# A change to a kernel

A Trainium2 kernel in raw Bass. Each change is traced through the code before it is run; then its result is given, and at the end why.

## The inputs

The reference program's inputs, by name, type and shape:

~~~text
x: float32 [3125, 256]
src: int32 [53125]
dst: int32 [53125]
edge_attr_128: float32 [53125, 128]
L0_gnn_W0: float32 [512, 406]
L0_gnn_b0: float32 [406]
L0_gnn_W1: float32 [406, 323]
L0_gnn_b1: float32 [323]
L0_gnn_W2: float32 [323, 256]
L0_gnn_b2: float32 [256]
L0_gnn_Wg: float32 [128, 256]
L1_gnn_W1: float32 [256, 256]
L1_gnn_b1: float32 [256]
L1_gnn_W2: float32 [256, 256]
L1_gnn_b2: float32 [256]
L2_gnn_W1l: float32 [256, 256]
L2_gnn_b1l: float32 [256]
L2_gnn_W1r: float32 [256, 256]
L2_gnn_W2l: float32 [256, 256]
L2_gnn_b2l: float32 [256]
L2_gnn_W2r: float32 [256, 256]
L2_gnn_W3l: float32 [256, 256]
L2_gnn_b3l: float32 [256]
L2_gnn_W3r: float32 [256, 256]
L3_gnn_W: float32 [256, 256]
L3_gnn_b: float32 [256]
~~~

## The kernel

This version passes the check below. Parts that the changes do not touch are left out, as marked.

~~~python
import math
from contextlib import ExitStack
import concourse.bass as bass
from concourse import mybir
F32 = mybir.dt.float32
F32R = mybir.dt.float32r
BF16 = mybir.dt.bfloat16
I32 = mybir.dt.int32
ALU = mybir.AluOpType
ACT = mybir.ActivationFunctionType
P = 128
NODES = 3125
T = 25
NP = P * T
D = 256
KD = D // P
# ... lines 17 to 19 left out
EP = G * GC * C
# ... lines 21 to 24 left out
LOW = slice(2 * H1R, H1Q)
H2, H2T, H2P = 324, 3, 108
SW = D + 1
MW = D + 2
B = 5
TB = T // B
BW = TB * P
NW = BW // 2
SLOTS = 11
EXACT = 256
OB = 16
ON = G * GC // OB
BK = T * B
RW = D + 4
NST = 544
# ... lines 40 to 46 stand in the diff
    if not (isinstance(value, int) and value <= 0):
        eng.wait_ge(sem, value)
class Chain:
    def __init__(self, eng, sem):
        self.eng, self.sem, self.base, self.n = eng, sem, 0, 0
    def start(self, base):
        self.base, self.n = base, 0
    def link(self, ins):
        self.note(ins)
        self.settle()
    def note(self, ins):
        self.n += 1
        ins.then_inc(self.sem, 1)
# ... lines 60 to 63 left out
def build(nc, xT, x, src_col, dst_col, edge_T, W0, b0, W1, b1, W2b, Wg, gW, gb1, gb2, Wl, bl, Wr, W3, b3, out):
    ctx = ExitStack()
    with ctx:
        def sb(name, shape, dt=F32, c=ctx):
            return c.enter_context(nc.sbuf_tensor(name, shape, dt))
        def sem(name, c=ctx):
            return c.enter_context(nc.semaphore(name))
# ... lines 71 to 79 left out
        bank = ctx.enter_context(nc.psum_tensor("bank", [P, 8 * 512], F32))
        psum = [bank[:, i * 512:(i + 1) * 512] for i in range(8)]
# ... lines 82 to 84 left out
        inv_src = sb("inv_src", [P, T])
        inv_dst = sb("inv_dst", [P, T])
        dinv = sb("dinv", [P, T])
        R_buf = sb("R_buf", [P, T * D])
        R = R_buf[:].rearrange("p (a c) -> p a c", a=T)
        T_buf = sb("T_buf", [P, 2 * KD * BW])
# ... lines 91 to 99 stand in the diff
            def esem(name):
                return sem(name, ec)
            edge_i = esb("edge_i", [P, 2, G * GC], I32)
            meta = esb("meta", [P, G * GC, 4])
            bucket_b = esb("bucket_b", [P, G * GC], BF16)
            p_b, a_b = esb("p_b", [P, G * GC], BF16), esb("a_b", [P, G * GC], BF16)
# ... lines 106 to 113 left out
            with ExitStack() as sc:
                def ssb(name, shape, dt=F32):
                    return sb(name, shape, dt, sc)
                def ssem(name):
                    return sem(name, sc)
                oh_s, oh_d = ssb("oh_s", [P, 4, OB, T], BF16), ssb("oh_d", [P, 4, OB, B], BF16)
                src_b, block_b = (ssb(n, [P, G * GC], BF16) for n in ("src_b", "block_b"))
                found = ssb("found", [T, GC, B])
                spread = ssb("spread", [T, GC, T, B])
                s_spread = ssem("s_spread")
                w0, w0h, w0l = (ssb(n, [P, 2 * KD, H1]) for n in ("w0", "w0h", "w0l"))
                xh, xl = (ssb(n, [P, 3, KD, P]) for n in ("xh", "xl"))
                s_w0h, s_w0l, s_xh, s_xl = (ssem(n) for n in ("s_w0h", "s_w0l", "s_xh", "s_xl"))
                b0_b = ssb("b0_b", [P, H1])
                xt = ssb("xt", [P, TB, KD, P])
                p_out = ssb("p_out", [P, TB, H1])
                q_out = ssb("q_out", [P, TB, H1])
                xf, qf, rf, mf = (ssb(n, [P, 2, G * GC]) for n in ("xf", "qf", "rf", "mf"))
                qi = ssb("qi", [P, 2, G * GC], I32)
                block_f, bucket_f, local = (ssb(n, [P, G * GC]) for n in ("block_f", "bucket_f", "local"))
                iota_s = ssb("iota_s", [P, NST])
                ones_f = ssb("ones_f", [P, P])
                tot4, base4 = ssb("tot4", [P, GC, BK]), ssb("base4", [P, GC, BK])
                tot, full, part, steps_r = (ssb(n, [P, BK]) for n in ("tot", "full", "part", "steps_r"))
                full_i = ssb("full_i", [P, BK], I32)
                totT, stepsT, jumpT = (ssb(n, [P, P]) for n in ("totT", "stepsT", "jumpT"))
                endT = ssb("endT", [P, 1])
                turned = ssb("turned", [P, 5])
# ... lines 142 to 149 stand in the diff
                s_ohv, s_tot = ssem("s_ohv"), ssem("s_tot")
                s_pq, s_pe, s_qe = ssem("s_pq"), ssem("s_pe"), ssem("s_qe")
                s_rows, s_turn, s_cols, s_sums, s_pre = (ssem(n) for n in ("s_rows", "s_turn", "s_cols", "s_sums", "s_pre"))
                s_tab, s_tev, s_base = ssem("s_tab"), ssem("s_tev"), ssem("s_base")
                s_xt = [ssem(f"s_xt{j}") for j in range(TB)]
                s_out = [ssem(f"s_out{j}") for j in range(TB)]
# ... lines 156 to 162 left out
                def _(sp):
# ... lines 164 to 167 left out
                    def load(n, j):
                        sp.dma_start(xt[:, j], xT_v[:, :, n * P:(n + 1) * P]).then_inc(s_xt[j], 16)
                    for j in range(TB):
                        load(j, j)
                    for n in range(T):
# ... lines 173 to 177 left out
                        if n + TB < T:
                            sp.wait_ge(s_xl, n + 1)
                            load(n + TB, j)
# ... lines 181 to 183 left out
                def _(pe):
                    pe.wait_ge(s_w0l, 1)
                    pe.wait_ge(s_cg, 5)
                    def totals(n):
                        pe.wait_ge(s_ohv, n + 1)
                        for slot in (n % 2, 2 + n % 2):
                            for c in range(OB):
                                at = c % GC * B
                                mm = pe.matmul(psum[7][0:T, at:at + B], oh_s[:, slot, c], oh_d[:, slot, c],
                                               start=(n == 0 and slot == 0 and c == 0),
                                               stop=(n == HN - 1 and slot >= 2 and c >= OB - GC),
                                               skip_group_check=True)
                        mm.then_inc(s_tot, 1)
                    def table(k):
                        what, half = k // 2, k % 2
                        wait(pe, s_tev, k)
                        cols = slice(half * NH, (half + 1) * NH)
                        lhs = [ones_f[0:BK - 1, :], jumpT[0:BK, 0:1], sign[0:BK - 1, 0:1]][what]
                        rows, used = (P if what == 0 else 1), (BK if what == 1 else BK - 1)
                        pe.matmul(psum[7][0:rows, 0:NH], lhs, ended[0:used, cols], start=True, stop=True,
                                  skip_group_check=True).then_inc(s_tab, 1)
                    for n in range(T):
# ... lines 206 to 220 left out
                        if n == AT_ROWS:
                            pe.wait_ge(s_spread, 1)
                            pe.matmul(psum[6][:, 0:GC * BK], ones_f[0:T, :], spread[:].rearrange("p c a b -> p (c a b)"),
                                      start=True, stop=True, skip_group_check=True).then_inc(s_tot, 1)
                        if n == AT_COLS:
                            pe.wait_ge(s_rows, 1)
                            pe.transpose(psum[7][0:BK, 0:P], tot[:], ident[:])
                            pe.transpose(psum[7][0:BK, P:2 * P], steps_r[:], ident[:]).then_inc(s_turn, 1)
                        if n == AT_SUMS:
# ... lines 230 to 234 left out
                            pe.matmul(psum[7][:, P:P + BK], stepsT[0:BK, :], upper[0:BK, 0:BK],
                                      start=True, stop=True, skip_group_check=True).then_inc(s_sums, 1)
                        if n >= AT_TAB:
                            if n == AT_TAB:
                                pe.wait_ge(s_pre, 1)
                                pe.matmul(psum[6][:, 0:GC * BK], ident[:], base4[:].rearrange("p c b -> p (c b)"),
                                          start=True, stop=False, skip_group_check=True).then_inc(s_base, 1)
# ... lines 242 to 246 left out
                def _(act):
# ... lines 248 to 253 left out
                    def round_x(n):
# ... lines 255 to 257 left out
                        act.copy(xh[:, n % 3].bitcast(F32R), xt[:, n % TB]).then_inc(s_xh, 1)
                    act.wait_ge(s_w, 32)
                    act.copy(w0h[:].bitcast(F32R), w0[:]).then_inc(s_w0h, 1)
                    round_x(0)
                    round_x(1)
                    for n in range(T):
# ... lines 264 to 268 left out
                        act.copy(p_out[:, j], psum[2 * (n % 3)][:, 0:H1]).then_inc(s_pe, 1)
                        if n == TB:
                            act.wait_ge(s_wl, 7 * 16)
                            act.copy(w1h[:, 0:H1F].bitcast(F32R), w1[:, 0:H1F]).then_inc(s_hi, 1)
                            act.copy(w1h[0:H1Q, H1F].bitcast(F32R), w1[0:H1Q, H1F]).then_inc(s_hi, 1)
                            act.copy(w2h[:].bitcast(F32R), w2[:]).then_inc(s_hi, 1)
                @block.gpsimd
                def _(pool):
                    pool.iota(iota[:], [[1, BW]], base=0, channel_multiplier=0,
# ... lines 278 to 285 left out
                    pool.iota(iota_s[:], [[1, NST]], base=0, channel_multiplier=0,
# ... lines 287 to 292 left out
                                           ).then_inc(s_xl, 1)
                    pool.wait_ge(s_cg, 7)
                    pool.wait_ge(s_xl, T)
                @block.vector
                def _(v):
                    ch = Chain(v, s_cd)
                    v.memset(ones_b[:], 1.0)
# ... lines 300 to 308 stand in the diff
                    ch.note(v.tensor_copy(iota_b[:], iota[:, 0:P]))
                    v.tensor_copy(before_b[:], upper[:])
                    v.tensor_scalar(rest_b[:], upper[:], -1.0, 1.0, ALU.mult, ALU.add)
                    for j, every in enumerate((slice(B - 1, BK - 1, 2 * B), slice(2 * B - 1, BK - 1, 2 * B),
                                               slice(0, BK - 1, 3), slice(1, BK - 1, 3), slice(2, BK - 1, 3))):
                        ch.note(v.tensor_reduce(turned[:, j:j + 1], ident[:, every], mybir.AxisListType.X, ALU.add))
# ... lines 315 to 321 stand in the diff
                    v.wait_ge(s_w0h, 1)
                    v.tensor_tensor(w0l[:].bitcast(F32R), w0[:], w0h[:], ALU.subtract).then_inc(s_w0l, 1)
                    ch.link(v.scalar_tensor_tensor(rf[:], qf[:], -float(T), xf[:], ALU.mult, ALU.add))
                    ch.link(v.tensor_scalar(mf[:], rf[:], float(T), None, ALU.is_ge))
                    ch.link(v.tensor_tensor(qf[:], qf[:], mf[:], ALU.add))
                    ch.link(v.scalar_tensor_tensor(rf[:], mf[:], -float(T), rf[:], ALU.mult, ALU.add))
                    ch.link(v.tensor_scalar(mf[:], rf[:], 0.0, None, ALU.is_lt))
                    ch.link(v.tensor_tensor(qf[:], qf[:], mf[:], ALU.subtract))
                    ch.link(v.scalar_tensor_tensor(rf[:], mf[:], float(T), rf[:], ALU.mult, ALU.add))
# ... lines 331 to 338 left out
                    ch.link(v.tensor_scalar(block_f[:], a_d, float(TB), None, ALU.is_ge))
                    for k in range(2, B):
                        ch.link(v.scalar_tensor_tensor(block_f[:], a_d, float(TB * k), block_f[:], ALU.is_ge, ALU.add))
                    shifted(1)
                    ch.link(v.scalar_tensor_tensor(bucket_f[:], a_s, float(B), block_f[:], ALU.mult, ALU.add))
                    ch.note(v.tensor_copy(src_b[:], a_s))
                    ch.note(v.tensor_copy(block_b[:], block_f[:]))
# ... lines 346 to 349 left out
                    def record():
                        flat_meta = lambda k: meta[:, :, k:k + 1].rearrange("p n o -> p (n o)")
                        ch.note(v.tensor_copy(p_b[:], p_d))
                        ch.note(v.tensor_copy(a_b[:], a_d))
                        ch.note(v.scalar_tensor_tensor(flat_meta(1), bucket_f[:], float(P), p_s, ALU.mult, ALU.add))
                        ch.link(v.scalar_tensor_tensor(local[:], a_d, float(P), p_d, ALU.mult, ALU.add))
                        ch.note(v.scalar_tensor_tensor(flat_meta(2), block_f[:], -float(BW), local[:],
                                                       ALU.mult, ALU.add))
                    def spread_out():
# ... lines 359 to 361 left out
                        v.tensor_tensor(spread[:], found[:].unsqueeze(2).broadcast_to(shape),
                                        ident[0:T, 0:T].unsqueeze(1).unsqueeze(3).broadcast_to(shape), ALU.mult
                                        ).then_inc(s_spread, 1)
                    def weights_low(step):
                        v.wait_ge(s_hi, 3)
                        mid = slice(H1R, 2 * H1R)
# ... lines 368 to 373 left out
                    def bucket_rows():
                        v.wait_ge(s_tot, HN + 1)
                        ch.link(v.tensor_copy(tot4[:].rearrange("p c b -> p (c b)"), psum[6][:, 0:GC * BK]))
                        ch.link(v.tensor_reduce(tot[:], tot4[:].rearrange("p c b -> p b c"),
                                                mybir.AxisListType.X, ALU.add))
                        ch.link(v.tensor_scalar(part[:], tot[:], 1.0 / C, None, ALU.mult))
# ... lines 380 to 385 left out
                    def bucket_columns():
                        v.wait_ge(s_turn, 1)
                        ch.note(v.tensor_copy(totT[0:BK], psum[7][0:BK, 0:P]))
                        ch.link(v.tensor_copy(stepsT[0:BK], psum[7][0:BK, P:2 * P]))
                        v.scalar_tensor_tensor(jumpT[0:BK], stepsT[0:BK], -float(C), totT[0:BK], ALU.mult, ALU.add
                                               ).then_inc(s_cols, 1)
                    def bucket_sums():
                        v.wait_ge(s_sums, 1)
                        ch.link(v.tensor_tensor(endT[0:BK], psum[7][0:BK, 3 * P:3 * P + 1], stepsT[0:BK, 0:1], ALU.add))
                        ch.note(v.tensor_scalar(ended[0:BK], iota_s[0:BK], endT[0:BK], None, ALU.is_ge))
                        ch.link(v.tensor_tensor(ends[0:1, :, 0:B],
                                                psum[7][0:1, P:P + BK].rearrange("p (a b) -> p a b", b=B),
                                                steps_r[0:1].rearrange("p (a b) -> p a b", b=B), ALU.add))
                        ch.note(v.memset(ends[0:1, T - 1, B - 1:B], NST))
                        ch.link(v.tensor_copy(base4[:, 0], psum[7][:, 0:BK]))
# ... lines 401 to 404 left out
                    def table(k):
                        what, half = k // 2, k % 2
                        cols = slice(half * NH, (half + 1) * NH)
                        got = psum[7][0:1, 0:NH]
                        v.wait_ge(s_tab, k + 1)
                        if what == 0:
                            ch.note(v.tensor_tensor(marked[0:1, cols], got, fours[0:1, cols], ALU.mult))
                            v.tensor_scalar(first_key[:, cols], psum[7][:, 0:NH], float(P), None, ALU.mult
                                            ).then_inc(s_tev, 1)
                            ch.settle()
                            at = slice(half * NH // 4, (half + 1) * NH // 4)
                            ch.link(v.tensor_reduce(words_f[0:1, at],
                                                    marked[0:1, cols].rearrange("p (k u) -> p k u", u=4),
                                                    mybir.AxisListType.X, ALU.add))
                            ch.note(v.tensor_copy(turn_words[0:1, at], words_f[0:1, at]))
                        elif what == 1:
                            v.scalar_tensor_tensor(row_f[0:1, cols], iota_s[0:1, cols], float(C), got,
                                                   ALU.mult, ALU.add).then_inc(s_tev, 1)
# ... lines 423 to 435 stand in the diff
                        if 0 <= m < HN:
                            wait(v, s_tot, m - 1)
                            for q in range(2):
                                at = slice((2 * m + q) * OB, (2 * m + q + 1) * OB)
                                for hot, width, of in ((oh_s, T, src_b), (oh_d, B, block_b)):
                                    last = v.tensor_tensor(hot[:, 2 * q + m % 2],
                                                           iota_b[:, 0:width].unsqueeze(1).broadcast_to([P, OB, width]),
                                                           of[:, at].unsqueeze(2).broadcast_to([P, OB, width]),
# ... lines 444 to 468 left out
            gidx = esb("gidx", [P, 2, 2, GC], I32)
            eT = esb("eT", [P, 2, GC * C])
            rows_out = esb("rows_out", [P, 2, GC, RW])
            sidx = esb("sidx", [P, 2, GC], I32)
            in_bucket = esb("in_bucket", [P, 2, GC, BK], BF16)
            in_p = esb("in_p", [P, 2, GC, P], BF16)
            in_a = esb("in_a", [P, 2, GC, T], BF16)
            ranked = esb("ranked", [P, GC, BK])
# ... lines 477 to 482 left out
            s_hot, s_rank, s_took, s_next, s_place = (esem(n) for n in ("s_hot", "s_rank", "s_took", "s_next", "s_place"))
# ... lines 484 to 487 left out
            class Turn:
                def __init__(self, it, a):
                    self.it, self.a = it, a
                def group(self, k):
                    return 2 * self.it + (self.a + k)
# ... lines 493 to 508 left out
            def _(sp):
                sp.dma_start(msgs[EP:EP + P, :], inert[:]).then_inc(s_in, 16)
                def body(t):
                    j, z = t.group(0), t.slot(0)
                    wait(sp, s_L2, (j - 1) * GC)
                    sp.dma_start(eT[:, z], edge_T[:, bass.ds(j * (GC * C), GC * C)]).then_inc(s_eT[z], 16)
# ... lines 515 to 517 left out
            def _(pool):
# ... lines 519 to 528 left out
                def body(t):
                    if t.has(-2) and t.has(1):
                        pool.wait_ge(s_L2, t.group(-2) * GC + 3)
                    if t.has(3):
                        pool.wait_ge(s_idx, t.group(3) + 1)
                        wait(pool, s_add, (t.group(3) - 1) * GC)
                        stand_alone(pool, s_up)
                        for c in range(GC):
                            gather(t, c, p_tab, 0, p_in)
                    if t.has(0):
                        pool.wait_ge(s_L1, H2T * t.group(0) + 1)
                        stand_alone(pool, s_up)
                    if t.has(3):
                        for c in range(GC):
                            gather(t, c, q_tab, 1, q_in)
                    ending = isinstance(t.it, int) and t.group(0) >= G
                    if t.has(-2):
                        pool.wait_ge(s_place, t.group(-2) + 1)
                        if not ending:
                            if t.has(-1):
                                pool.wait_ge(s_L2, t.group(-1) * GC + 1)
                            pool.wait_ge(s_msg, (t.group(-2) + 1) * GC)
                            stand_alone(pool, s_up)
                        for c in range(GC):
                            if ending:
                                pool.wait_ge(s_msg, t.group(-2) * GC + c + 1)
                                stand_alone(pool, s_up)
                            scatter(t, c)
# ... lines 557 to 561 left out
            def _(pe):
# ... lines 563 to 576 left out
                def first(t, m):
# ... lines 578 to 583 left out
                    cols = slice(m * H2P, (m + 1) * H2P)
# ... lines 585 to 606 left out
                def places_before(t):
# ... lines 608 to 610 left out
                    pe.wait_ge(s_hot, j + 1)
                    add_to_ranks(t, before_b).then_inc(s_rank, 1)
                def places_after(t):
# ... lines 614 to 616 left out
                    if t.has(0):
                        pe.wait_ge(s_hot, j + 2)
                    at = isinstance(j, int)
# ... lines 620 to 624 left out
                def body(t):
                    transposes(t, 0)
                    transposes(t, 1)
                    first(t, 0)
                    places_before(t)
                    transposes(t, 2)
                    first(t, 1)
                    transposes(t, 3)
                    second(t, 0)
                    second(t, 1)
                    first(t, 2)
                    second(t, 2)
                    second(t, 3)
                    places_after(t)
                edge_loop(pe, body, -1, 3, G - 1, G + 1)
            @blk.scalar
            def _(act):
# ... lines 642 to 654 left out
                def second_tanh(t, m):
# ... lines 656 to 658 left out
                    rows = H2P - 1 if m == H2T - 1 else H2P
# ... lines 660 to 663 left out
                    act.activation(hidden2h[0:rows, z, m].bitcast(F32R), src, ACT.Tanh,
                                   bias=b1c[0:rows, m:m + 1]).then_inc(s_hi2, 1)
                    act.wait_ge(s_hi2, H2T * j + m + 1)
                    act.activation(src, src, ACT.Tanh, bias=b1c[0:rows, m:m + 1]).then_inc(s_th2, 1)
                def gate_out(t, c):
# ... lines 669 to 673 left out
                    act.copy(gate[:, c], bO[c % 2][:, D:2 * D]).then_inc(s_gt, 1)
                def body(t):
                    first_tanh(t, 0)
                    first_tanh(t, 1)
                    second_tanh(t, 0)
                    first_tanh(t, 2)
                    second_tanh(t, 1)
                    first_tanh(t, 3)
                    gate_out(t, 0)
                    gate_out(t, 1)
                    second_tanh(t, 2)
                    gate_out(t, 2)
                    gate_out(t, 3)
                edge_loop(act, body, -1, 3, G - 1, G + 1)
            @blk.vector
            def _(v):
                ch = Chain(v, s_vc)
                def table_rows(z, g):
                    at = bass.ds(g * GC, GC)
                    v.tensor_copy(gidx[:, z], edge_i[:, :, at]).then_inc(s_idx, 1)
# ... lines 694 to 732 left out
                def one_hots(t):
# ... lines 734 to 736 left out
                    at = bass.ds(j * GC, GC)
# ... lines 738 to 741 left out
                    v.tensor_tensor(in_bucket[:, z], count_to[:, 0:BK].unsqueeze(1).broadcast_to([P, GC, BK]),
                                    bucket_b[:, at].unsqueeze(2).broadcast_to([P, GC, BK]), ALU.is_equal
                                    ).then_inc(s_hot, 1)
                def places(t):
# ... lines 746 to 749 left out
                    v.tensor_tensor(ranked[:], bR[:, 0:GC * BK].rearrange("p (c b) -> p c b", c=GC), in_bucket[:, z],
                                    ALU.mult).then_inc(s_took, 1)
# ... lines 752 to 757 left out
                    v.tensor_copy(rows_out[:, z, :, D:RW], meta[:, bass.ds(j * GC, GC), :]).then_inc(s_place, 1)
                def message(t, c):
# ... lines 760 to 763 left out
                    v.tensor_tensor(rows_out[:, z, c, 0:D], bO[c % 2][:, 0:D], gate[:, c],
                                    ALU.mult).then_inc(s_msg, 1)
                def body(t):
                    one_hots(t)
                    first_low(t, 0)
                    first_low(t, 1)
                    add(t, 0)
                    second_low(t, 0)
                    places(t)
                    first_low(t, 2)
                    add(t, 1)
                    second_low(t, 1)
                    first_low(t, 3)
                    add(t, 2)
                    message(t, 0)
                    message(t, 1)
                    add(t, 3)
                    second_low(t, 2)
                    message(t, 2)
                    message(t, 3)
# ... lines 784 to 800 left out
        S = {n: sem("a_" + n) for n in "w0 wl wt pc g ev gt gh lin u tr xh xl rm h cast cp sq vc v2 vt r".split()}
# ... lines 802 to 804 left out
        KINDS = ["gcn", "sage", "sage", "last"]
        UNITS, EARLY = T, T - TB
        sides = lambda k: (k % 2, 1 - k % 2)
# ... lines 808 to 817 left out
        def add_tile(pe, k, b, i, a, dt):
# ... lines 819 to 826 left out
            mm = pe.matmul(psum[i].rearrange("p (w c) -> p w c", w=2),
                           ring[:, m % SLOTS, i * P:(i + 1) * P].bitcast(dt),
                           parts[sides(k)[0]][:, :, a].bitcast(dt), start=(a == 0), stop=(a == T - 1))
# ... lines 830 to 841 left out
        with ExitStack() as pc:
# ... lines 843 to 846 left out
            HOTS, LOADS = 8, 32
            rows = R_buf[:, 0:RS * RW].rearrange("p (u c) -> p u c", u=RS)
            at_src = psb("at_src", [P, HOTS, P])
            at_dst = psb("at_dst", [P, HOTS, BW], BF16)
            iota_h = psb("iota_h", [P, BW], mybir.dt.float16)
            none = psb("none", [P, CW])
            none_b = psb("none_b", [P, 512], BF16)
            spare = psb("spare", [P, 2, SW])
# ... lines 855 to 858 left out
            minus_one, two = psb("minus_one", [P, 1]), psb("two", [P, 1])
            most = psb("most", [P, 4])
            cells = psb("cells", [P, 2, BW])
            s_row = [psem(f"s_row{u}") for u in range(RS)]
            s_none, s_hot, s_step = (psem(n) for n in ("s_none", "s_hot", "s_step"))
            s_turns, s_cells, s_sums = psem("s_turns"), psem("s_cells"), psem("s_sums")
            s_number, s_y, s_mean = (psem(n) for n in ("s_number", "s_y", "s_mean"))
            s_var, s_std, s_hn, s_xs = (psem(n) for n in ("s_var", "s_std", "s_hn", "s_xs"))
            s_high, s_low, s_unit = (psem(n) for n in ("s_high", "s_low", "s_unit"))
            s_sq, s_deg, s_most, s_turned = (psem(n) for n in ("s_sq", "s_deg", "s_most", "s_turned"))
            s_floor, s_inverse, s_xn = (psem(n) for n in ("s_floor", "s_inverse", "s_xn"))
            s_power, s_error, s_shift = (psem(n) for n in ("s_power", "s_error", "s_shift"))
# ... lines 871 to 877 stand in the diff
                def load(i, u, at):
                    sp.dma_start(rows[:, u], msgs[bass.ds(at, P), :]).then_inc(s_row[u], 16)
                def body(it, first):
                    _, at = nc.values_load_multi_w_load_instructions(
                        step_row[0:1, bass.ds(it * RS, RS)], engines=[sp.engine], min_val=0, max_val=EP,
                        skip_runtime_bounds_check_because="the table is built between 0 and EP")
                    for u in range(RS):
                        if not first:
                            sp.wait_ge(s_step, it * RS + (u - RS + 1))
                        load(it * RS + u, u, at[u])
                body(0, True)
# ... lines 889 to 892 left out
                with sp.Fori(1, NST // RS) as it:
                    body(it, False)
# ... lines 895 to 901 left out
            def _(v):
                v.memset(none_b[:], 0.0).then_inc(s_none, 1)
                v.memset(none[:], 0.0).then_inc(s_none, 1)
                v.memset(minus_one[:], -1.0).then_inc(s_none, 1)
                v.memset(two[:], 2.0).then_inc(s_none, 1)
# ... lines 907 to 910 left out
                v.tensor_reduce(most[:, 0:1], degree[:], mybir.AxisListType.X, ALU.max).then_inc(s_most, 1)
                ch.link(v.tensor_scalar(inv_dst[:], degree[:], 1.0, None, ALU.max))
                ch.note(v.reciprocal(inv_dst[:], inv_dst[:]))
                v.wait_ge(s_sq, 2)
                ch.note(v.reciprocal(dinv[:], dinv[:]))
                v.wait_ge(s_turned, 1)
                ch.link(v.tensor_reduce(most[0:1, 1:2], psum[5][0:1, 0:P], mybir.AxisListType.X, ALU.max))
                ch.link(v.tensor_scalar(most[0:1, 2:3], most[0:1, 1:2], float(EXACT), None, ALU.is_gt))
                v.tensor_copy(many[:], most[0:1, 2:3]).then_inc(s_most, 1)
                v.wait_ge(s_none, 5)
                def body(it, first):
                    _, words = nc.values_load_multi_w_load_instructions(
                        turn_words[0:1, bass.ds(it * (LOADS // 4), LOADS // 4)], engines=[v.engine], min_val=0,
                        max_val=64 * BK, skip_runtime_bounds_check_because="turns before a step and up to three more")
                    for u in range(LOADS):
                        v.wait_ge(s_row[u % RS], 16 * (it * (LOADS // RS) + (u // RS + 1)))
                        wait(v, s_step, it * LOADS + (u - HOTS + 1) if not (first and u < HOTS) else 0)
                        v.tensor_scalar(at_dst[:, u % HOTS], iota_h[:], rows[:, u % RS, D + 2:D + 3], None,
                                        ALU.is_equal)
                        before = (words[u // 4] >> 6) & 127
                        if u % 4:
                            before = before + ((words[u // 4] >> (6 - 2 * (u % 4))) & 3)
                        v.wait_ge(s_turns, before + 1)
                        v.tensor_scalar(at_src[:, u % HOTS], iota[:, 0:P],
                                        first_key[:, bass.ds(it * LOADS + u, 1)], rows[:, u % RS, D + 1:D + 2],
                                        ALU.add, ALU.is_equal).then_inc(s_hot, 1)
                body(0, True)
                with v.Fori(1, NST // LOADS) as it:
                    body(it, False)
            @block.tensor
            def _(pe):
                pe.wait_ge(s_none, 1)
                for k in (0, 1, 2, 3, 4, 6, 7):
                    mm = pe.matmul(psum[k][:, :], none_b[:, 0:P], none_b[:], start=True, stop=False,
                                   skip_group_check=True)
                mm.then_inc(s_turns, 2)
                pe.wait_ge(s_most, 1)
                pe.transpose(psum[5][0:1, 0:P], most[:, 0:1], ident[:]).then_inc(s_turned, 1)
                pe.wait_ge(s_most, 2)
# ... lines 950 to 974 stand in the diff
                        if u < TB:
                            pe.wait_ge(s_high, TB)
                            pe.wait_ge(s_low, TB)
                        else:
                            pe.wait_ge(s_high, u + 1)
                            pe.wait_ge(s_low, u + 1)
                        unit(pe, 0, 0, u, dt)
                pe.wait_ge(s_most, 2)
                exact = pe.value_load(many[0:1, 0:1], min_val=0, max_val=1)
# ... lines 984 to 988 left out
            def _(pool):
                pool.tensor_copy(ident_r[:].bitcast(F32R), ident[:]).then_inc(s_unit, 1)
                def body(a, z):
                    pool.wait_ge(s_sums, a + 1)
                    wait(pool, s_floor, a - 1)
                    stand_alone(pool, s_up)
                    pool.tensor_scalar(number[:, z], spare[:, z, D:SW], 1.0, None, ALU.max).then_inc(s_number, 1)
                    pool.wait_ge(s_xn, a + 1)
                    wait(pool, s_hn, a - 1)
                    stand_alone(pool, s_up)
                    pool.tensor_tensor(y[:, z], xin[:, z], spare[:, z, 0:D], ALU.add).then_inc(s_y, 1)
                    pool.wait_ge(s_std, a + 1)
                    wait(pool, s_inverse, a - 1)
                    stand_alone(pool, s_up)
                    pool.tensor_tensor(inverse[:, z], std[:, z], minus_one[:], ALU.pow).then_inc(s_power, 1)
                    pool.wait_ge(s_high, a + 1)
                    stand_alone(pool, s_up)
                    pool.tensor_tensor(flat(low0, a).bitcast(F32R), xs[:, z], flat(high0, a), ALU.subtract
                                       ).then_inc(s_low, 1)
                body(0, 0)
                body(1, 1)
                with pool.Fori(1, T // 2) as h:
                    body(2 * h, 0)
                    body(2 * h + 1, 1)
                body(T - 1, 0)
# ... lines 1014 to 1017 left out
            def _(act):
                def load_x(a, z):
                    act.dma_start(xin[:, z], x_v[:, bass.ds(a, 1)].rearrange("p a c -> p (a c)")).then_inc(s_xin[z], 16)
# ... lines 1021 to 1026 left out
                def weigh(a, z):
# ... lines 1028 to 1030 left out
                    act.copy(inv_src[:, bass.ds(a, 1)], number[:, z])
# ... lines 1032 to 1046 left out
                def normed(a, z):
# ... lines 1048 to 1050 left out
                    act.activation(error[:, z], error[:, z], ACT.Identity, scale=-1.0, bias=two[:]).then_inc(s_error, 1)
# ... lines 1052 to 1058 left out
                def scaled(a, z):
                    d = dinv[:, bass.ds(a, 1)]
# ... lines 1061 to 1064 left out
                def body(a, z):
                    _, end = nc.values_load_multi_w_load_instructions(
                        ends[0:1, bass.ds(a, 1), 0:B].rearrange("p a b -> p (a b)"), engines=[act.engine],
                        min_val=1, max_val=NST, skip_runtime_bounds_check_because="the table is built between 1 and NST")
                    for b in range(B):
                        k = a * B + b
                        w = k % 2
                        act.wait_ge(s_step, end[b] & 1023)
                        wait(act, s_out[w], 16 * (k // 2))
                        at = k % 3 * CW
                        src = bC[:, at:at + CW].rearrange("p (q c) -> p q c", q=2)[:, :, 0:NW]
                        act.copy(cells[:, w].rearrange("p (q c) -> p q c", q=2), src).then_inc(s_cells, 1)
                        act.wait_ge(s_cells, k + 1)
                        act.copy(src, none[:, 0:2 * NW].rearrange("p (q c) -> p q c", q=2)).then_inc(s_turns, 1)
                        act.dma_start(counts_v[b, :, bass.ds(a, 1), :].rearrange("p a c -> p (a c)"), cells[:, w]
                                      ).then_inc(s_out[w], 16)
                        if b == B - 1:
                            wait(act, s_y, a - 1)
                            act.copy(spare[:, z], bS[:, z * 512:z * 512 + SW]).then_inc(s_sums, 1)
                            act.wait_ge(s_sums, a + 1)
                            act.copy(bS[:, z * 512:z * 512 + SW], none[:, 0:SW])
                        if a == 0:
                            continue
                        if b == 0:
                            weigh(a - 1, 1 - z)
                        if b == 1:
                            spread(a - 1, 1 - z, a + 1 < T)
                        if b == 2:
                            normed(a - 1, 1 - z)
                        if b == 3:
                            scaled(a - 1, 1 - z)
                for a in range(T):
                    body(a, a % 2)
# ... lines 1098 to 1101 left out
                act.wait_ge(s_sums, T)
                act.wait_ge(s_out[0], 16 * (BK // 2 + 1))
                act.wait_ge(s_out[1], 16 * (BK // 2))
# ... lines 1105 to 1109 left out
        with ExitStack() as ac:
            tile = T_buf[:, 0:TB * D].rearrange("p (i c) -> p i c", i=TB)
            xT_h, xT_l = xT[:, 0:2], xT[:, 2:4]
            bias_r, tmp, aux, aT_row = (T_buf[:, (TB + j) * D:(TB + j + 1) * D] for j in range(4))
# ... lines 1114 to 1116 left out
            by_half = lambda X: X.rearrange("p (k n) -> p k n", k=KD)
# ... lines 1118 to 1122 left out
            Y = lambda k, part, t: parts[sides(k)[1]][:, part, t]
            def at(**steps):
# ... lines 1125 to 1129 left out
            STEADY = {
                "gcn": at(pr=[8, 12, 16, 19, 22], tr=[6, 10, 14, 17, 20], ta=[0, 4, 8, 12, 15], lin=[1, 5, 9, 13, 16]),
                "sage": at(tr=[1, 5, 9, 13, 17], pr=[3, 7, 11, 15, 19]),
                "last": at(tr=[5, 9, 13, 16, 19], pr=[7, 11, 15, 18, 21]),
            }
            OVER = {
                "gcn": at(pr=[7, 10, 13, 16, 19], tr=[5, 8, 11, 14, 17], ta=[0, 3, 6, 9, 12], lin=[1, 4, 7, 10, 13]),
                "sage": at(tr=[0, 3, 6, 9, 12], pr=[2, 5, 8, 11, 14]),
# ... lines 1138 to 1169 left out
            with nc.Block() as block:
                @block.sync
                def _(sp):
# ... lines 1173 to 1187 left out
                def _(pool):
# ... lines 1189 to 1193 left out
                    for k in range(4):
# ... lines 1195 to 1201 left out
                        cols = slice(0, width(k))
                        pool.wait_ge(S["wl"] if k > 0 else S["w0"], [64, 64, 112, 144][k])
                        wait(pool, S["rm"], k * T)
                        pool.tensor_copy(w_h[:, :, cols].bitcast(F32R), w_raw[:, :, cols]).then_inc(S["wt"], 1)
# ... lines 1206 to 1218 left out
                def _(pe):
                    def tile_step(k, b, what, i):
# ... lines 1221 to 1223 left out
                        if what == "ta":
                            pe.wait_ge(S["ev"], n + 1)
                            wait(pe, S["gh"], t)
                            wait(pe, S["xl"], turned["tr"])
# ... lines 1228 to 1239 left out
                        elif what == "tr":
                            pe.wait_ge(S["h"], n + 1)
                            wait(pe, S["xl"], n)
                            wait(pe, S["gh"], turned["ta"])
                            turned["tr"] = n + 1
                            of = tile[:, i] if KINDS[k] == "sage" else own[:, t]
# ... lines 1246 to 1248 left out
                        else:
# ... lines 1250 to 1256 left out
                            to, cols = bY[:, 0:width(k)], slice(0, width(k))
# ... lines 1258 to 1290 left out
                    turned = {}
# ... lines 1292 to 1321 left out
                def _(act):
                    def widened(n, q):
# ... lines 1324 to 1327 left out
                        act.copy(AT_exact[n % 4][:, at_q].bitcast(F32R), turned_b[z][:, at_q]).then_inc(S["gh"], 1)
# ... lines 1329 to 1334 left out
                    def step(k, b, what, i):
                        t = b * TB + i
                        n, r = k * T + t, normed_before(k, t)
                        if what == "g":
                            act.wait_ge(S["gt"], t + 1)
                            wait(act, S["lin"], t)
                            act.copy(aT, by_half(bT)).then_inc(S["gh"], 1)
# ... lines 1342 to 1344 left out
                        elif what == "x":
                            act.wait_ge(S["tr"], n + 1)
                            wait(act, S["rm"], n if k == 0 else n - 1)
                            act.copy(xT_h[:, buf(k, n)].bitcast(F32R), by_half(bT)).then_inc(S["xh"], 1)
                        elif k < 3:
                            act.wait_ge(S["rm"], n + 1)
                            act.copy(Y(k, 0, t).bitcast(F32R), bY[:, 0:D]).then_inc(S["cp"], 1)
                        else:
                            act.wait_ge(S["v2"], t + 1)
                            act.copy(Y(k, 0, t).bitcast(F32R), aux).then_inc(S["cp"], 1)
# ... lines 1355 to 1394 left out
                def _(v):
                    ch = Chain(v, S["vc"])
                    def summed(k, b, i):
# ... lines 1398 to 1411 left out
                        v.scalar_tensor_tensor(tile[:, i], U[:, D:2 * D], inv_dst[:, t:t + 1], tmp,
                                               ALU.mult, ALU.add).then_inc(S["ev"], 1)
# ... lines 1414 to 1416 left out
                    def normed(k, b, i):
# ... lines 1418 to 1440 left out
                        v.tensor_scalar(own[:, t], tmp, mv[:, i, 0:1], rstd[:, i:i + 1],
                                        ALU.subtract, ALU.mult).then_inc(S["h"], 1)
# ... lines 1443 to 1473 left out
                    for n in range(T):
# ... lines 1475 to 1480 left out
                        v.scalar_tensor_tensor(f_tmp[:, z], U[:, D:2 * D], inv_src[:, n:n + 1], f_tmp[:, z],
                                               ALU.mult, ALU.add).then_inc(S["ev"], 1)
# ... lines 1483 to 1492 left out
                        v.tensor_scalar(f_out[:, z], f_tmp[:, z], mv[:, z, 0:1], rstd[:, z:z + 1],
                                        ALU.subtract, ALU.mult).then_inc(S["h"], 1)
# ... lines 1495 to 1537 left out
~~~

## The check

Each version is built for the chip and then run in the instruction-level simulator with its race detector on. The run must end, and the outputs must be finite and agree with the reference within bounds. A version can fail by a data race, a semaphore race, a deadlock, NaN or inf, wrong values, a read of memory that it has not written, or a refusal by the build. The simulator fills memory that was never written with NaN and refuses most reads of bytes that still belong to an earlier tile. The race detector takes semaphore waits and drains, with what follows from them, as order. Queue order serves between TensorE's matmuls and transposes, except in the row-tile case below; on another engine it does not order a compute instruction's write after an earlier compute instruction's read, whatever the distance. It also counts as data races, when nothing orders them, two engines on one PSUM bank and 32-partition quadrant, reads included; two matmuls from different row tiles of one tiling mode into one bank and quadrant; and two Pool instructions in which different Q7 cores both read or both write the same 16 partitions, the cores being counted from each operand's start partition. A wait on an engine's compute instruction covers its earlier compute instructions. Most reads of SBUF or PSUM bytes last written under another tensor's name are refused, padding included.

## Change 1, to the kernel above

~~~diff
--- before.py
+++ after.py
@@ -40,7 +40,7 @@
 NH = NST // 2
 RS = 16
 CW = 2 * 512
-CODES, CODE = 8, 8
+PLACE, SIDE = 1024, 4096
 CELLS = NP * NP
 EPS = 1e-5
 def wait(eng, sem, value):
@@ -91,9 +91,9 @@
         first_key = T_buf[:, BW:BW + NST]
         iota = T_buf[:, 0:BW]
         step_row = T_buf[0:1, BW + NST:BW + 2 * NST].bitcast(I32)
-        step_bits = T_buf[0:1, BW + 2 * NST:BW + 2 * NST + NST // CODES].bitcast(I32)
-        turn_words = T_buf[0:1, BW + 3 * NST - NST // 4:BW + 3 * NST].bitcast(I32)
-        ends = T_buf[0:1, BW + 3 * NST:BW + 3 * NST + BK].bitcast(I32).rearrange("p (a b) -> p a b", b=B)
+        places = T_buf[0:1, BW + 2 * NST:BW + 3 * NST].bitcast(I32)
+        turn_words = T_buf[0:1, BW + 3 * NST:BW + 3 * NST + NST // 4].bitcast(I32)
+        ends = T_buf[0:1, BW + 13 * NST // 4:BW + 13 * NST // 4 + BK].bitcast(I32).rearrange("p (a b) -> p a b", b=B)
         with ExitStack() as ec:
             def esb(name, shape, dt=F32):
                 return sb(name, shape, dt, ec)
@@ -142,8 +142,7 @@
                 sign = ssb("sign", [P, 1])
                 ended = ssb("ended", [P, NST])
                 row_f = ssb("row_f", [1, NST])
-                powers, marked = ssb("powers", [1, NST]), ssb("marked", [1, NST])
-                bits_f = ssb("bits_f", [1, NST // CODES])
+                marked = ssb("marked", [1, NST])
                 fours, words_f = ssb("fours", [1, NST]), ssb("words_f", [1, NST // 4])
                 s_w, s_idx = ssem("s_w"), ssem("s_idx")
                 s_hi, s_cg, s_cd, s_bk = ssem("s_hi"), ssem("s_cg"), ssem("s_cd"), ssem("s_bk")
@@ -300,9 +299,6 @@
                     v.memset(ones_f[:], 1.0)
                     ch.note(v.memset(meta[:], 1.0))
                     ch.note(v.memset(ends[:], 1))
-                    for u in range(CODES):
-                        ch.note(v.memset(powers[:].rearrange("p (k u) -> p k u", u=CODES)[:, :, u:u + 1],
-                                         float(CODE ** u)))
                     for u, weight in enumerate((64 - 16 - 4 - 1, 16, 4, 1)):
                         ch.note(v.memset(fours[:].rearrange("p (k u) -> p k u", u=4)[:, :, u:u + 1], float(weight)))
                     v.wait_ge(s_cg, 5)
@@ -315,7 +311,9 @@
                     v.wait_ge(s_idx, 32)
                     ch.link(v.tensor_copy(xf[:], edge_i[:]))
                     ch.link(v.tensor_tensor(sign[:], turned[:, 0:1], turned[:, 1:2], ALU.subtract))
-                    for j, weight in ((2, 2.0), (3, 2.0), (4, -4.0)):
+                    ch.link(v.scalar_tensor_tensor(sign[:], sign[:], float(SIDE // PLACE), turned[:, 2:3],
+                                                   ALU.mult, ALU.add))
+                    for j, weight in ((3, 1.0), (4, -2.0)):
                         ch.link(v.scalar_tensor_tensor(sign[:], turned[:, j:j + 1], weight, sign[:], ALU.mult, ALU.add))
                     ch.link(v.tensor_scalar(qi[:], xf[:], 1.0 / T, -0.48, ALU.mult, ALU.add))
                     ch.link(v.tensor_copy(qf[:], qi[:]))
@@ -423,13 +421,8 @@
                             v.wait_ge(s_tev, k + 1)
                             v.tensor_scalar(step_row[0:1, cols], row_f[0:1, cols], float(EP), None, ALU.min)
                         else:
-                            v.tensor_tensor(marked[0:1, cols], got, powers[0:1, cols], ALU.mult).then_inc(s_tev, 1)
-                            v.wait_ge(s_tev, k + 1)
-                            at = slice(half * NH // CODES, (half + 1) * NH // CODES)
-                            ch.link(v.tensor_reduce(bits_f[0:1, at],
-                                                    marked[0:1, cols].rearrange("p (k u) -> p k u", u=CODES),
-                                                    mybir.AxisListType.X, ALU.add))
-                            v.tensor_copy(step_bits[0:1, at], bits_f[0:1, at])
+                            v.tensor_scalar(places[0:1, cols], got, 1.0, float(PLACE), ALU.add, ALU.mult
+                                            ).then_inc(s_tev, 1)
                     v.wait_ge(s_cg, 7)
                     for n in range(T):
                         m = n - LATE
@@ -871,7 +864,7 @@
             s_xin = [psem(f"s_xin{z}") for z in range(2)]
             high0, low0 = parts[0][:, 0], parts[0][:, 1]
             s_out = [psem(f"s_out{z}") for z in range(2)]
-            bC, bS = bank[:, 0:3 * CW], bank[:, 3 * CW:4 * CW]
+            bC, bS = bank[:, CW:4 * CW], bank[:, 0:CW]
             block = pc.enter_context(nc.Block())
             @block.sync
             def _(sp):
@@ -950,25 +943,26 @@
                 pe.matmul(psum[5][:, :], none_b[:, 0:P], none_b[:], start=True, stop=False,
                           skip_group_check=True).then_inc(s_turns, 1)
                 pe.wait_ge(s_turns, 3)
-                def body(it):
-                    words = LOADS // CODES
-                    _, bits = nc.values_load_multi_w_load_instructions(
-                        step_bits[0:1, bass.ds(it * words, words)], engines=[pe.engine], min_val=0,
-                        max_val=CODE ** CODES - 1, skip_runtime_bounds_check_because="a word holds CODES codes")
-                    for u in range(LOADS):
-                        i = it * LOADS + u
-                        code = bits[u // CODES] >> (3 * (u % CODES))
-                        at, at_sum = ((code >> 1) & 3) * CW, (code & 1) * 512
-                        pe.wait_ge(s_hot, i + 1)
-                        for half in range(2):
-                            pe.matmul(bank[:, half * 512:half * 512 + 3 * CW + 512][:, bass.ds(at, NW)],
-                                      at_src[:, u % HOTS].bitcast(BF16)[:, 1:2 * P:2],
-                                      at_dst[:, u % HOTS, half * NW:(half + 1) * NW],
-                                      start=False, stop=False, skip_group_check=True)
-                        pe.matmul(bS[:, bass.ds(at_sum, SW)], at_src[:, u % HOTS], rows[:, u % RS, 0:SW],
-                                  start=False, stop=False, skip_group_check=True).then_inc(s_step, 1)
-                with pe.Fori(0, NST // LOADS) as it:
-                    body(it)
+                def load(k):
+                    _, words = nc.values_load_multi_w_load_instructions(
+                        places[0:1, 8 * k:8 * k + 8], engines=[pe.engine], min_val=0, max_val=SIDE + 3 * PLACE,
+                        skip_runtime_bounds_check_because="one of three places and one of two sides")
+                    return words
+                words = load(0)
+                for i in range(NST):
+                    u = i % LOADS
+                    word = words[i % 8]
+                    at, at_sum = word & (3 * PLACE), (word >> 12) * 512
+                    pe.wait_ge(s_hot, i + 1)
+                    for half in range(2):
+                        pe.matmul(bank[:, half * 512:3 * CW + (half + 1) * 512][:, bass.ds(at, NW)],
+                                  at_src[:, u % HOTS].bitcast(BF16)[:, 1:2 * P:2],
+                                  at_dst[:, u % HOTS, half * NW:(half + 1) * NW],
+                                  start=False, stop=False, skip_group_check=True)
+                    pe.matmul(bank[:, bass.ds(at_sum, SW)], at_src[:, u % HOTS], rows[:, u % RS, 0:SW],
+                              start=False, stop=False, skip_group_check=True).then_inc(s_step, 1)
+                    if i % 8 == 7 and i + 1 < NST:
+                        words = load(i // 8 + 1)
                 def ahead(dt):
                     pe.wait_ge(s_turns, BK + 3)
                     for u in range(EARLY):
~~~

### Trace

**Step 1. Hunks, in order.**
- Constants: `CODES, CODE` become `PLACE, SIDE = 1024, 4096`.
- Views in `T_buf`: `step_bits` (68 words) becomes `places` (544 words); `turn_words` and `ends` move.
- `powers` and `bits_f` are removed; `marked` stays.
- The `powers` memsets are removed.
- `sign` weights: side times 4, then +1, +1, -2.
- `table(k)`, last kind: one `tensor_scalar` writes `places`, increments `s_tev`.
- `bC` moves to columns 1024:4096 (banks 2-7), `bS` to 0:1024 (banks 0, 1).
- PE step loop: the hardware loop is replaced by 544 unrolled steps, with eight words loaded at a time; the matmul destinations are re-based.

**Step 2. Do the new views collide?** `T_buf` has 2*2*640 = 2560 columns. `iota` 0:640, `first_key` 640:1184, `step_row` 1184:1728, `places` 1728:2272, `turn_words` 2272:2408. `ends` starts at 640 + 13*544//4 = 640 + 1768 = 2408 and runs to 2533. All are disjoint and inside 2560.

**Step 3. Are the words right?** `turned[:, 0]` marks buckets 4, 14, ...; column 1 marks 9, 19, ...; columns 2, 3, 4 mark indices 0, 1, 2 modulo 3. `sign` = 4*(t0 - t1) + t2 + t3 - 2*t4. For a step in bucket k the ended buckets are 0..k-1, so `got` = 4*side + k%3.
- k=0: 0. k=1: 1. k=2: 2. k=3: 1+1-2 = 0.
- k=5: ended 0..4 gives 1+1-2+1+1 = 2, plus 4 from bucket 4, so 6: place 2, side 1.
- k=124: ended 0..123 gives 124%3 = 1, and a = 24 gives side 0.

`places` = (got + 1)*1024 = 4096*side + 1024*(place+1). The maximum is 7168 = `SIDE + 3 * PLACE`. These integers are exact in fp32. Each update of `sign` goes through `ch.link`, which settles before the next read.

**Step 4. Are the words written before PE reads them?** Tables k=4 and k=5 write halves 0:272 and 272:544 of `places`, together all 544 words. The read in `load(k)` is in a later `nc.Block`, as is the read of `step_row`. The removed `v.wait_ge(s_tev, k + 1)` guarded the reduction of `marked`, which is also gone for this kind. The `s_tev` increment now sits on the PSUM read itself, so PE still cannot overwrite `psum[7]` for k=5 before table 4 was read. VectorE takes one PSUM input and writes SBUF, which is legal. With `powers` gone, no printed reader of it remains.

**Step 5. Do matmul destinations match the readers?** `word & 3072` gives 1024, 2048 or 3072. For half 0 the slice is `bank[:, 0:3584]`; for half 1 it is `bank[:, 512:4096]`. The largest end is 3072 + 320 = 3392 < 3584. Absolute starts are 1024*(place+1) + 512*half, equal to `bC` at `k % 3 * CW` plus q*512. The sums go to `word >> 12` times 512, so 0 or 512, equal to `bS[z*512]`. SW = 257 stays in one bank. The eight-word loads: i=0 uses load(0); after i=7 load(1); after i=535 load(67), covering words 536:544; i=543 loads none. `HOTS` and `RS` indices match because 32 divides evenly by both.

**Step 6. Start of the phase.** PE zeroes banks 0, 1, 2, 3, 4, 6, 7 and increments `s_turns` by 2. Bank 5 holds the transposed maximum, read by VectorE before `s_most` reaches 2; PE then zeroes it. Bank 5 now belongs to place 1 rather than place 2. Could place 1 be used too early? `pe.wait_ge(s_turns, 3)` stands before every step, and the Trainium skill's page on TensorE says matmuls start and complete in program order. Closed.

**Step 7. Reuse inside the loop.** Bucket k waits for `before + 1` = k+1 turns, hence k-2 clears by ScalarE. `bS` side z of unit a is next used by bucket 5(a+2), which needs 5a+8 clears. ScalarE's clear of `bS` for a lies after clear number 5a+5 and before 5a+6, and a wait on a later ScalarE instruction covers the earlier one. So the sides are safe from a=0 through the last reuse.

**Step 8. End of the loop: who next writes banks 0 and 1?** `ahead` starts with `pe.wait_ge(s_turns, BK + 3)`, that is 128. It then runs `unit(pe, 0, 0, u, dt)`, and `add_tile` writes `psum[i].rearrange(...)` with `start=(a == 0)`. The layer's block has five tiles, so the targets are the low banks, bank 0 included. Before the change those were banks of `bC`, whose last clear is exactly turn 128; `bS` was in banks 6 and 7, which tiles 0-4 do not touch.

Now `bS` is banks 0 and 1. ScalarE's order for a=24, z=0, b=4:
1. `act.copy(src, none...).then_inc(s_turns, 1)`: value 3 + 125 = 128.
2. DMA of the cells.
3. `wait(act, s_y, a - 1)`.
4. `act.copy(spare[:, z], bS[:, z * 512:z * 512 + SW]).then_inc(s_sums, 1)`, a read of columns 0:257, bank 0.
5. `act.copy(bS[:, z * 512:...], none[:, 0:SW])`, a write of bank 0.

PE is released by item 1, while items 4 and 5 come later.

**Step 9. Does another PE wait cover items 4 and 5?** For u < 5 PE waits `s_high` and `s_low` at 5; for u up to 19 at most 20. Those come from `scaled` and Pool work on units 0..19, finished by about a=20. None reaches unit 24. `s_sums` at 25 is awaited by Pool for unit 24 and by ScalarE in and after its loop; none of these feeds values 5..20. The ring waits are in lines left out of `unit` and the sync queue. Their cells for block 0, sources 0..19, date from k = 5a ≤ 95. Even a wait for the last cells' DMA, `s_out[0]` at 1008, covers only item 2, issued before the `bS` copies. No printed line orders the unit-0 matmul into `psum[0]` after them.

**Step 10. Consequence.** A TensorE write and ScalarE accesses fall on the same bytes of bank 0, all quadrants, unordered. The Trainium skill's PSUM page treats TensorE against ScalarE on one bank and quadrant as a collision. The final `bS` clear could also erase unit-0 partial sums, and the `spare` copy could take adjacency sums, but those depend on timing.

**Step 11. Weighing.** Layout, encoding, bounds and start-up hold. The fault is the handover: the wait for 128 turns protects `bC` but not the last copy and clear of `bS`, while the moved `bS` lies under the first layer's output banks. The race detector would report it ahead of any wrong output. The remaining doubt is a hidden wait in `unit`. The forecast is a data race on PSUM bank 0.

Verdict before the run: it fails with a data race (chance of passing: 10 in 100).

### Result

The version failed with a data race.

~~~text
PsumBankConflict: PSUM bank conflict (core 0): PE WRITE(bank) and the earlier Activation READ(bank) both use PSUM bank 0, partitions 0-31, and nothing orders them: the earlier instruction is Activation instruction #2695 and engine PE is only synchronized with Activation instructions through #2693.
Prior Instruction I-22181 : ACT TensorCopy wait:S[s_y]>=23 out=[dt.float32@spare_set:[[514, 128], [1, 257]]] in=[dt.float32@bank_set:[[4096, 128], [1, 257]]]  update:S[s_sums]++1
Current Instruction I-19681 :  PE Matmult wait:S[a_A0]>=16 out=[dt.float32@bank_set:[[4096, 128], [1, 512]]] in=[dt.float32r@parts0_set:[[12800, 128], [6400, 2], [1, 256]], dt.float32r@ring_set:[[7040, 128], [1, 128]]] start_tensor_calc=True stop_tensor_calc=False tile_size=(128, 128) tile_position=(0, 0) 
~~~

## Trying a fix

Step 8 found this: PE's `start_tensor_calc=True` write to bank 0 meets Activation #2695, the `spare` copy waiting `s_y` >= 23, so a=24; PE is synchronized only through #2693. A repair must order that read before `ahead`, and order or drop the needless last clear.

~~~diff
--- before.py
+++ after.py
@@ -966,4 +966,5 @@
                 def ahead(dt):
                     pe.wait_ge(s_turns, BK + 3)
+                    pe.wait_ge(s_sums, T)
                     for u in range(EARLY):
                         if u < TB:
@@ -1077,5 +1078,6 @@
                             act.copy(spare[:, z], bS[:, z * 512:z * 512 + SW]).then_inc(s_sums, 1)
                             act.wait_ge(s_sums, a + 1)
-                            act.copy(bS[:, z * 512:z * 512 + SW], none[:, 0:SW])
+                            if a + 1 < T:
+                                act.copy(bS[:, z * 512:z * 512 + SW], none[:, 0:SW])
                         if a == 0:
                             continue
~~~

`s_sums` reaches 25 at the a=24 read, so the first `start=True` matmul follows it. The clear for a=23 precedes turn 128, and no clear for a=24 remains; no later step accumulates there. ScalarE reaches that read without needing anything from `ahead`, so no waiting cycle appears. The leftover sums in bank 0 are overwritten by the starting matmul. The remaining risk is a second fault in left-out lines, which looks small. Chance of passing: 90 in 100.

The patched version passed the check.

The run confirms that the read order and the guard together remove the conflict; neither hunk was run alone, and the patched version was not run on a chip. The patch cures the fault and keeps the new bank layout. It gives up the overlap of `ahead` with the last `spare` copy. Moving the `if b == B - 1` copies before the `s_turns` increment would be another place to mend; that was not run.

## Why change 1 failed

Deciding rule: two engines on one PSUM bank and quadrant need an order, by the check's rules and the Trainium skill's PSUM page. Before the change `bS` lay in banks 6 and 7, outside the five output tiles, and turn 128 covered the last use of `bC`. That page says the chip raises `PSUM_COLLISION` and gives wrong reads or dropped writes, so on a chip the results can be wrong when the accesses overlap, and also when the matmul comes before the copy or the clear (not run).

The trace in hindsight. The forecast was right, and steps 8 and 9 decided it. Step 9 left open a wait hidden in `unit` and the ring waits; the message settles that, since TensorE had no order after the `spare` copy although its matmul also waits on `S[a_A0]>=16`. The trace's extra effect, the late clear of bank 0 erasing unit-0 sums, belongs to the same missing order; the patched version has no such clear.

To carry over. When accumulators trade PSUM banks, check the wait that hands each bank to the next phase against the last read and the last clear of its new occupant. A count that covered the old occupant may be reached before the new one's final accesses.
